# DLRM tower: samples on the partitions for layers 2 and 3, the last two layers finished on the Vector engine, DMA issue spread over two queues and one turn moved earlier

A Trainium2 kernel in raw Bass, reviewed for correctness before it was run.

## The reference

~~~python
import numpy as np
import jax
import jax.numpy as jnp
def _softmax(x, axis=-1):
    return jax.nn.softmax(x, axis=axis)
def _gelu(x):
    return jax.nn.gelu(x, approximate=True)
def _silu(x):
    return jax.nn.silu(x)
def _sigmoid(x):
    return jax.nn.sigmoid(x)
def _layernorm(x, axis=-1, eps=1e-05):
    m = jnp.mean(x, axis=axis, keepdims=True)
    v = jnp.var(x, axis=axis, keepdims=True)
    return (x - m) / jnp.sqrt(v + eps)
def _scatter_add(tgt, idx, src, axis=0):
    return tgt.at[idx].add(src)
def _segment_sum(src, seg, n):
    return jax.ops.segment_sum(src, seg, n)
kernel_name = 'mk_dlrm_tower_d1_rec_r8_4ba464'
def setup_inputs(seed: int=0):
    np.random.seed(seed)
    _w = jnp.asarray
    def _rec_inputs():
        import jax
        import jax.numpy as jnp
        _tk = jax.random.key(seed)
        ids = jnp.stack([jax.random.randint(jax.random.fold_in(_tk, 200 + f), (512,), 0, v, jnp.int32) for f, v in enumerate([125000, 1000, 1250, 1250, 1250, 1000, 1250, 1000, 1250, 1000, 12500, 12500, 1000, 12500, 1250, 1250, 12500, 12500, 1000, 1250, 12500, 1250, 12500, 12500, 1000, 1000])], axis=1)
        tbl_0 = 0.05 * jax.random.normal(jax.random.fold_in(_tk, 500 + 0), (125000, 128), jnp.float32)
        tbl_1 = 0.05 * jax.random.normal(jax.random.fold_in(_tk, 500 + 1), (1000, 128), jnp.float32)
        tbl_2 = 0.05 * jax.random.normal(jax.random.fold_in(_tk, 500 + 2), (1250, 128), jnp.float32)
        tbl_3 = 0.05 * jax.random.normal(jax.random.fold_in(_tk, 500 + 3), (1250, 128), jnp.float32)
        tbl_4 = 0.05 * jax.random.normal(jax.random.fold_in(_tk, 500 + 4), (1250, 128), jnp.float32)
        tbl_5 = 0.05 * jax.random.normal(jax.random.fold_in(_tk, 500 + 5), (1000, 128), jnp.float32)
        tbl_6 = 0.05 * jax.random.normal(jax.random.fold_in(_tk, 500 + 6), (1250, 128), jnp.float32)
        tbl_7 = 0.05 * jax.random.normal(jax.random.fold_in(_tk, 500 + 7), (1000, 128), jnp.float32)
        tbl_8 = 0.05 * jax.random.normal(jax.random.fold_in(_tk, 500 + 8), (1250, 128), jnp.float32)
        tbl_9 = 0.05 * jax.random.normal(jax.random.fold_in(_tk, 500 + 9), (1000, 128), jnp.float32)
        tbl_10 = 0.05 * jax.random.normal(jax.random.fold_in(_tk, 500 + 10), (12500, 128), jnp.float32)
        tbl_11 = 0.05 * jax.random.normal(jax.random.fold_in(_tk, 500 + 11), (12500, 128), jnp.float32)
        tbl_12 = 0.05 * jax.random.normal(jax.random.fold_in(_tk, 500 + 12), (1000, 128), jnp.float32)
        tbl_13 = 0.05 * jax.random.normal(jax.random.fold_in(_tk, 500 + 13), (12500, 128), jnp.float32)
        tbl_14 = 0.05 * jax.random.normal(jax.random.fold_in(_tk, 500 + 14), (1250, 128), jnp.float32)
        tbl_15 = 0.05 * jax.random.normal(jax.random.fold_in(_tk, 500 + 15), (1250, 128), jnp.float32)
        tbl_16 = 0.05 * jax.random.normal(jax.random.fold_in(_tk, 500 + 16), (12500, 128), jnp.float32)
        tbl_17 = 0.05 * jax.random.normal(jax.random.fold_in(_tk, 500 + 17), (12500, 128), jnp.float32)
        tbl_18 = 0.05 * jax.random.normal(jax.random.fold_in(_tk, 500 + 18), (1000, 128), jnp.float32)
        tbl_19 = 0.05 * jax.random.normal(jax.random.fold_in(_tk, 500 + 19), (1250, 128), jnp.float32)
        tbl_20 = 0.05 * jax.random.normal(jax.random.fold_in(_tk, 500 + 20), (12500, 128), jnp.float32)
        tbl_21 = 0.05 * jax.random.normal(jax.random.fold_in(_tk, 500 + 21), (1250, 128), jnp.float32)
        tbl_22 = 0.05 * jax.random.normal(jax.random.fold_in(_tk, 500 + 22), (12500, 128), jnp.float32)
        tbl_23 = 0.05 * jax.random.normal(jax.random.fold_in(_tk, 500 + 23), (12500, 128), jnp.float32)
        tbl_24 = 0.05 * jax.random.normal(jax.random.fold_in(_tk, 500 + 24), (1000, 128), jnp.float32)
        tbl_25 = 0.05 * jax.random.normal(jax.random.fold_in(_tk, 500 + 25), (1000, 128), jnp.float32)
        _rk = jax.random.fold_in(_tk, 7)
        r_dense_x = -0.000514642 + 1.00011 * jax.random.normal(jax.random.fold_in(_rk, 101), (512, 128), jnp.float32)
        W_top1 = 0.0456912 * jax.random.normal(jax.random.fold_in(_tk, 801), (479, 512), jnp.float32)
        W_top2 = 0.0441942 * jax.random.normal(jax.random.fold_in(_tk, 802), (512, 256), jnp.float32)
        W_top3 = 0.0625 * jax.random.normal(jax.random.fold_in(_tk, 803), (256, 1), jnp.float32)
        b_top1 = jnp.zeros((512,), jnp.float32)
        b_top2 = jnp.zeros((256,), jnp.float32)
        return (r_dense_x, ids, tbl_0, tbl_1, tbl_2, tbl_3, tbl_4, tbl_5, tbl_6, tbl_7, tbl_8, tbl_9, tbl_10, tbl_11, tbl_12, tbl_13, tbl_14, tbl_15, tbl_16, tbl_17, tbl_18, tbl_19, tbl_20, tbl_21, tbl_22, tbl_23, tbl_24, tbl_25, W_top1, b_top1, W_top2, b_top2, W_top3)
    r_dense_x, ids, tbl_0, tbl_1, tbl_2, tbl_3, tbl_4, tbl_5, tbl_6, tbl_7, tbl_8, tbl_9, tbl_10, tbl_11, tbl_12, tbl_13, tbl_14, tbl_15, tbl_16, tbl_17, tbl_18, tbl_19, tbl_20, tbl_21, tbl_22, tbl_23, tbl_24, tbl_25, W_top1, b_top1, W_top2, b_top2, W_top3 = _rec_inputs()
    def _L0_rec_setup():
        import jax, jax.numpy as jnp
        import numpy as np
        F = 26
        D = 128
        B = 2048
        _TRIU_I, _TRIU_J = np.triu_indices(F + 1, k=1)
        _TRIU_I = jnp.asarray(_TRIU_I)
        _TRIU_J = jnp.asarray(_TRIU_J)
        key = jax.random.key(seed)
        k1, k2 = jax.random.split(key)
        sparse_x = jax.random.normal(k1, (B, F, D), dtype=jnp.float32)
        dense_x = jax.random.normal(k2, (B, D), dtype=jnp.float32)
        return {'sparse_x': sparse_x, 'dense_x': dense_x}
    _L0_rec_all = _L0_rec_setup()
    _L0_rec_in = {k: v for k, v in _L0_rec_all.items() if k in ()}
    del _L0_rec_all
    return {'r_dense_x': r_dense_x, 'ids': ids, 'tbl_0': tbl_0, 'tbl_1': tbl_1, 'tbl_2': tbl_2, 'tbl_3': tbl_3, 'tbl_4': tbl_4, 'tbl_5': tbl_5, 'tbl_6': tbl_6, 'tbl_7': tbl_7, 'tbl_8': tbl_8, 'tbl_9': tbl_9, 'tbl_10': tbl_10, 'tbl_11': tbl_11, 'tbl_12': tbl_12, 'tbl_13': tbl_13, 'tbl_14': tbl_14, 'tbl_15': tbl_15, 'tbl_16': tbl_16, 'tbl_17': tbl_17, 'tbl_18': tbl_18, 'tbl_19': tbl_19, 'tbl_20': tbl_20, 'tbl_21': tbl_21, 'tbl_22': tbl_22, 'tbl_23': tbl_23, 'tbl_24': tbl_24, 'tbl_25': tbl_25, 'W_top1': W_top1, 'b_top1': b_top1, 'W_top2': W_top2, 'b_top2': b_top2, 'W_top3': W_top3}
def reference(r_dense_x, ids, tbl_0, tbl_1, tbl_2, tbl_3, tbl_4, tbl_5, tbl_6, tbl_7, tbl_8, tbl_9, tbl_10, tbl_11, tbl_12, tbl_13, tbl_14, tbl_15, tbl_16, tbl_17, tbl_18, tbl_19, tbl_20, tbl_21, tbl_22, tbl_23, tbl_24, tbl_25, W_top1, b_top1, W_top2, b_top2, W_top3):
    import jax
    import jax.numpy as jnp
    def _L0_rec_ref(sparse_x, dense_x):
        import jax, jax.numpy as jnp
        import numpy as np
        F = 26
        D = 128
        B = 2048
        _TRIU_I, _TRIU_J = np.triu_indices(F + 1, k=1)
        _TRIU_I = jnp.asarray(_TRIU_I)
        _TRIU_J = jnp.asarray(_TRIU_J)
        combined = jnp.concatenate([sparse_x, dense_x[:, None, :]], axis=1)
        interact = jnp.einsum('bfd,bgd->bfg', combined, combined)
        return interact[:, _TRIU_I, _TRIU_J]
    e = jnp.stack([tbl_0[ids[:, 0]], tbl_1[ids[:, 1]], tbl_2[ids[:, 2]], tbl_3[ids[:, 3]], tbl_4[ids[:, 4]], tbl_5[ids[:, 5]], tbl_6[ids[:, 6]], tbl_7[ids[:, 7]], tbl_8[ids[:, 8]], tbl_9[ids[:, 9]], tbl_10[ids[:, 10]], tbl_11[ids[:, 11]], tbl_12[ids[:, 12]], tbl_13[ids[:, 13]], tbl_14[ids[:, 14]], tbl_15[ids[:, 15]], tbl_16[ids[:, 16]], tbl_17[ids[:, 17]], tbl_18[ids[:, 18]], tbl_19[ids[:, 19]], tbl_20[ids[:, 20]], tbl_21[ids[:, 21]], tbl_22[ids[:, 22]], tbl_23[ids[:, 23]], tbl_24[ids[:, 24]], tbl_25[ids[:, 25]]], axis=1)
    z = _L0_rec_ref(e, r_dense_x)
    z = z.reshape(z.shape[0], -1)
    h = jnp.concatenate([z, r_dense_x], axis=1)
    h = jnp.maximum(h @ W_top1 + b_top1, 0.0)
    h = jnp.maximum(h @ W_top2 + b_top2, 0.0)
    y = h @ W_top3
    return y
_drawn_inputs = setup_inputs
def setup_inputs(seed=0):
    import zlib
    import numpy as np
    out = dict(_drawn_inputs(seed))
    spreads = {'b_top1': (0.0, 0.1), 'b_top2': (0.0, 0.1)}
    factors = {}
    for name, (base, spread) in spreads.items():
        noise = np.random.default_rng([zlib.crc32(name.encode()), seed]).standard_normal(out[name].shape)
        drawn = base * np.exp(spread * noise) if base else spread * noise
        out[name] = jnp.asarray(drawn.astype(out[name].dtype))
    for name, factor in factors.items():
        out[name] = (out[name] * factor).astype(out[name].dtype)
    return out
~~~

## The kernel before

This version passed the check below.

~~~python
from contextlib import ExitStack
import concourse.bass as bass
from concourse import mybir
F32 = mybir.dt.float32
F16 = mybir.dt.float16
BF16 = mybir.dt.bfloat16
U32 = mybir.dt.uint32
I32 = mybir.dt.int32
I16 = mybir.dt.int16
ALU = mybir.AluOpType
ACT = mybir.ActivationFunctionType
P = 128
BATCH = 512
D = 128
TILES = BATCH // P
NTAB = 26
NVEC = NTAB + 1
SLOTS = 32
FIRST = 7
FEW = [(a, g) for g in range(FIRST) for a in range(g)]
QUAD = 4
NCOL = NVEC - FIRST
PART_COLS = NCOL // 4
BATCH_AT = [0, 48, 96, P]
BATCHES = len(BATCH_AT) - 1
SPARE = SLOTS - NVEC
FEW_PER_CHUNK = 4 * SPARE
FEW_CHUNKS = -(-len(FEW) // FEW_PER_CHUNK)
FEW_COLS = (FEW_CHUNKS - 1) * P + SLOTS
FEW_PARTS = 3
FEW_GO = len(FEW) // FEW_PARTS
assert len(FEW) == FEW_PARTS * FEW_GO and FEW_CHUNKS == 2 and len(FEW) - FEW_PER_CHUNK <= SPARE
GRAM_ROWS = SLOTS * (QUAD - 1) + NVEC
H1, H2 = 512, 256
HC1, HC2 = H1 // P, H2 // P
BANK = 512
WARM_UP = 8
RING = 3
HOT = [1, 5, 7, 9, 12, 18, 24]
HOT_ROWS = 1000
HOT_PARTS = 125
CHUNKS = HOT_ROWS // HOT_PARTS
PADDED_ROWS = P * CHUNKS
COLD = [f for f in range(NTAB) if f not in HOT]
GROUP_SIZES = [3, 4, 4, 4, 2, 1, 1]
LATE_HOT = 25
LATE_TILE = 2
SLOT_FIELD = [NTAB] + COLD + HOT
LOOKUPS = HOT + [LATE_HOT]
assert COLD[-1] == LATE_HOT
TURNED = 1 + len(COLD)
GROUPS = [list(range(1 + sum(GROUP_SIZES[:g]), 1 + sum(GROUP_SIZES[:g + 1]))) for g in range(len(GROUP_SIZES))]
assert GROUPS[-1] == [TURNED - 1]
NG = len(GROUPS)
def groups_of(t):
    return NG if t < LATE_TILE else NG - 1
FEW_AFTER = 2
TURNS_AFTER = [[[0, 1], [2, 3], [4, 5], [6]], [[1, 2], [3, 4], [5], []], [[1, 2], [3], [4], [5]]]
EARLY_TURNS = [[], [0], [1], [2, 3], [4, 5, 6], []]
def build(nc, x, x_t, ids, hot_ids_in, hot_tables, tables, w1_pairs, w1_dense, b1, w2, b2, w3, out):
    n_hot = len(HOT)
    n_look = len(LOOKUPS)
    assert all(t.shape[0] == PADDED_ROWS for t in hot_tables)
    with ExitStack() as ctx:
        def sb(name, shape, dt):
            return ctx.enter_context(nc.sbuf_tensor(name, shape, dt))
        def psum(name, shape, dt=F32):
            return ctx.enter_context(nc.psum_tensor(name, shape, dt))
        def sem(name):
            return ctx.enter_context(nc.semaphore(name))
        idx = sb("idx", [P, TILES, NTAB], U32)
        rows = sb("rows", [P, TILES, TURNED, D], F32)
        ident = sb("ident", [P, P], F32)
        XT = sb("XT", [P, BATCH, SLOTS], F32)
        denseT = sb("denseT", [P, BATCH], F32)
        few = sb("few", [P, TILES, FEW_COLS], F32)
        few_prod = sb("few_prod", [P, 2, D], F32)
        PAIRS = sb("PAIRS", [P, PART_COLS, BATCH], F32)
        W1P = sb("W1P", [P, PART_COLS, H1], F32)
        W1D = sb("W1D", [P, H1], F32)
        W2 = sb("W2", [P, HC1, H2], F32)
        W3 = sb("W3", [P, HC2], F32)
        B1 = sb("B1", [P, HC1], F32)
        B2 = sb("B2", [P, HC2], F32)
        h1 = sb("h1", [P, HC1, P], F32)
        h2 = sb("h2", [P, HC2, P], F32)
        y = sb("y", [1, BATCH], F32)
        hot_tab = [sb(f"hot_tab{i}", [P, CHUNKS * D], F32) for i in range(RING)]
        hot_rest = [sb(f"hot_rest{i}", [P, CHUNKS * D], F32) for i in range(2)]
        hot_low = [sb(f"hot_low{i}", [P, CHUNKS * D], BF16) for i in range(2)]
        hot_ids = sb("hot_ids", [P, n_look, BATCH], I16)
        onehot = [sb(f"onehot{i}", [P, CHUNKS, BATCH], BF16) for i in range(2)]
        first_row_i = sb("first_row_i", [P, 1], I32)
        first_row = sb("first_row", [P, 1], F32)
        turn_ps = [psum(f"turn_ps{i}", [P, BANK]) for i in range(2)]
        gram_ps = psum("gram_ps", [P, 4, BANK])
        h1_ps = psum("h1_ps", [P, HC1, P])
        h2_ps = psum("h2_ps", [P, BANK])
        idx_in = sem("idx_in")
        dense_in = sem("dense_in")
        dense_t_in = sem("dense_t_in")
        dense_placed = sem("dense_placed")
        w1_in = sem("w1_in")
        w2_in = sem("w2_in")
        bias_in = sem("bias_in")
        hot_in = [sem(f"hot_in{i}") for i in range(RING)]
        ids_first_in = sem("ids_first_in")
        ids_next_in = sem("ids_next_in")
        ids_rest_in = sem("ids_rest_in")
        gathered = [sem(f"gathered{g}") for g in range(NG)]
        ident_zero = sem("ident_zero")
        ident_ready = sem("ident_ready")
        iota_ready = sem("iota_ready")
        first_row_ready = sem("first_row_ready")
        padding_clear = sem("padding_clear")
        few_cleared = sem("few_cleared")
        rest_ready = sem("rest_ready")
        low_ready = sem("low_ready")
        onehot_ready = sem("onehot_ready")
        turned = sem("turned")
        turn_read = {"act": sem("turn_read_act"), "dve": sem("turn_read_dve")}
        gram_ready = sem("gram_ready")
        few_step = sem("few_step")
        pairs_zero = sem("pairs_zero")
        pairs_act = sem("pairs_act")
        pairs_dve = sem("pairs_dve")
        h1_sum = sem("h1_sum")
        h1_ready = sem("h1_ready")
        h2_sum = sem("h2_sum")
        h2_ready = sem("h2_ready")
        h1_ready_dve = sem("h1_ready_dve")
        h2_ready_dve = sem("h2_ready_dve")
        y_sum = sem("y_sum")
        y_ready = sem("y_ready")
        stored = sem("stored")
        block = ctx.enter_context(nc.Block())
        last_hot = ("hot", n_hot - 1, 1, TILES)
        late_hot = ("hot", n_hot, LATE_TILE, TILES)
        fills = []
        for n in range(n_hot - 1):
            fills += [("hot", n, 0, TILES)] + [("turn", 0, g) for g in EARLY_TURNS[n]]
        fills.append(("hot", n_hot - 1, 0, 1))
        n_first = len(fills)
        for t in range(TILES):
            fills.append(("few", t))
            if t == 0:
                fills.append(last_hot)
            if t < TILES - 1:
                fills += [("turn", t + 1, g) for g in range(groups_of(t + 1))]
            if t == LATE_TILE - 1:
                fills.append(late_hot)
        fill_no = {item: i for i, item in enumerate(fills)}
        reader = ["act" if i < n_first or item in (last_hot, late_hot) or (item[0] == "turn" and item[2] % 2 == 0) else "dve"
                  for i, item in enumerate(fills)]
        few_bank = {t: turn_ps[fill_no[("few", t)] % 2] for t in range(TILES)}
        other_bank = turn_ps[1 - fill_no[("few", TILES - 1)] % 2]
        def fill_bank(i):
            early = [turn_ps[0][:], turn_ps[1][:], gram_ps[:, 0, :], gram_ps[:, 1, :]]
            return early[i % 4] if i < n_first else turn_ps[i % 2][:]
        def bank_before(i):
            if i < n_first:
                return i - 4
            return max([j for j in range(n_first) if j % 4 == i % 2], default=-1) if i - 2 < n_first else i - 2
        def wait_emptied(eng, upto):
            for who in ("act", "dve"):
                count = reader[:upto + 1].count(who)
                if count:
                    eng.wait_ge(turn_read[who], count)
        def fills_for_tile(t):
            return max(i for i, item in enumerate(fills)
                       if (item[2] <= t < item[3] if item[0] == "hot" else item[0] == "turn" and item[1] == t))
        def hot_done(n):
            return max(i for i, item in enumerate(fills) if item[:2] == ("hot", n)) + 1
        def gather_count(g):
            return len(GROUPS[g])
        def load_hot(eng, n):
            if n >= RING:
                eng.wait_ge(turned, hot_done(n - RING))
            eng.dma_start(hot_tab[n % RING][:], hot_tables[n].rearrange("(p c) d -> p (c d)", c=CHUNKS)) \
                .then_inc(hot_in[n % RING], 16)
        @block.sync
        def _(sp):
            sp.dma_start(idx[:], ids).then_inc(idx_in, 16)
            load_hot(sp, 0)
            sp.dma_start(hot_ids[:, 1:3, :], hot_ids_in[:, 1:3, :]).then_inc(ids_next_in, 16)
            load_hot(sp, 1)
            sp.dma_start(rows[:, :, 0, :], x.rearrange("(t p) d -> p t d", p=P)).then_inc(dense_in, 16)
            sp.dma_start(hot_ids[:, 3:n_look, :], hot_ids_in[:, 3:n_look, :]).then_inc(ids_rest_in, 16)
            sp.dma_start(denseT[:], x_t).then_inc(dense_t_in, 16)
            for n in range(2, n_hot - 1):
                load_hot(sp, n)
            sp.dma_start(W1P[:], w1_pairs).then_inc(w1_in, 16)
            sp.dma_start(W1D[:], w1_dense).then_inc(w1_in, 16)
            load_hot(sp, n_hot - 1)
            load_hot(sp, n_hot)
            sp.dma_start(B1[:], b1).then_inc(bias_in, 16)
            sp.dma_start(B2[:], b2).then_inc(bias_in, 16)
            sp.dma_start(W2[:], w2.rearrange("(c p) n -> p c n", p=P)).then_inc(w2_in, 16)
            sp.dma_start(W3[:], w3).then_inc(w2_in, 16)
            sp.wait_ge(y_ready, TILES)
            sp.dma_start(out.rearrange("b o -> o b"), y[:]).then_inc(stored, 16)
            sp.wait_ge(stored, 16)
        @block.gpsimd
        def _(pool):
            pool.wait_ge(ident_zero, 1)
            pool.affine_select(out=ident[:], in_=ident[:], compare_op=ALU.not_equal, fill=1.0, base=0,
                               pattern=[[-1, P]], channel_multiplier=1).then_inc(ident_ready, 1)
            pool.iota(first_row_i[:], pattern=[[1, 1]], base=0, channel_multiplier=-CHUNKS).then_inc(iota_ready, 1)
            nc.gpsimd.memset(few[:], 0.0).then_inc(few_cleared, 1)
            pool.wait_ge(idx_in, 16)
            for t in range(TILES):
                for g in range(groups_of(t)):
                    if t:
                        pool.wait_ge(gathered[g], 16 * gather_count(g) * t)
                    for s in GROUPS[g]:
                        f = SLOT_FIELD[s]
                        pool.indirect_dma_start(
                            rows[:, t, s, :], None, tables[f],
                            bass.IndirectOffsetOnAxis(ap=idx[:, t, f:f + 1], axis=0)) \
                            .then_inc(gathered[g], 16)
        def empty_bank(eng, copy, i):
            eng.wait_ge(turned, i + 1)
            ps = fill_bank(i)
            item = fills[i]
            if item[0] == "hot":
                _, n, a, b = item
                slot = TURNED + n if n < n_hot else TURNED - 1
                copy(XT[:, a * P:b * P, slot], ps[:, 0:(b - a) * P]).then_inc(turn_read[reader[i]], 1)
                return
            _, t, g = item
            s0, n = GROUPS[g][0], len(GROUPS[g])
            here = slice(t * P, (t + 1) * P)
            copy(XT[:, here, s0:s0 + n],
                 ps[:, 0:n * P].rearrange("d (f s) -> d s f", f=n)).then_inc(turn_read[reader[i]], 1)
        def h1_out(t, n):
            if t == TILES - 1:
                return [h1_ps[:, 0, :], gram_ps[:, 2, 0:P], other_bank[:, 0:P], few_bank[t][:, 0:P]][n]
            return h1_ps[:, n, :]
        def h2_out(t, n):
            if t == TILES - 1 and n == 1:
                return gram_ps[:, 3, 0:P]
            return h2_ps[:, n * P:(n + 1) * P]
        def y_out(t):
            return gram_ps[0:1, 1, 0:P] if t == TILES - 1 else h2_ps[0:1, H2:H2 + P]
        def move_pairs(eng, copy, t, i, quads, done):
            eng.wait_ge(gram_ready, BATCHES * t + i + 1)
            fours = (BATCH_AT[i + 1] - BATCH_AT[i]) // (2 * QUAD)
            banks = gram_ps[:, 2 * (i % 2):2 * (i % 2) + 2, 0:fours * QUAD * NCOL]
            b0, b1 = t * P + BATCH_AT[i], t * P + BATCH_AT[i + 1]
            for j in quads:
                for s in range(4):
                    cols = slice(j * NCOL + s * PART_COLS, j * NCOL + (s + 1) * PART_COLS)
                    src = banks[32 * j:32 * j + NVEC].rearrange("a k (q n) -> a k q n", q=fours)[:, :, :, cols]
                    dst = PAIRS[32 * s:32 * s + NVEC, :, b0:b1] \
                        .rearrange("a n (k q j) -> a k q j n", q=fours, j=QUAD)[:, :, :, j, :]
                    last = copy(dst, src)
            last.then_inc(done, 1)
        @block.scalar
        def _(act):
            def copy(dst, src):
                return nc.scalar.copy(dst, src)
            def relu1(t, n):
                nc.scalar.activation(h1[:, n, :], h1_out(t, n), ACT.Relu,
                                     bias=B1[:, n:n + 1]).then_inc(h1_ready, 1)
            def relu2(t, n):
                nc.scalar.activation(h2[:, n, :], h2_out(t, n), ACT.Relu,
                                     bias=B2[:, n:n + 1]).then_inc(h2_ready, 1)
            def keep_y(t):
                act.wait_ge(y_sum, t + 1)
                copy(y[0:1, t * P:(t + 1) * P], y_out(t)).then_inc(y_ready, 1)
            def zero_pairs(a, b):
                zeros = few[:, 0:1, 0:P].broadcast_to([P, b - a, P])
                for c in range(TILES):
                    cols = slice(c * P, (c + 1) * P)
                    last = nc.scalar.activation(PAIRS[:, a:b, cols], zeros, ACT.Identity)
                last.then_inc(pairs_zero, 1)
            act.dma_start(hot_ids[:, 0, :], hot_ids_in[:, 0, :]).then_inc(ids_first_in, 16)
            act.wait_ge(few_cleared, 1)
            zero_pairs(0, PART_COLS // 2)
            zero_pairs(PART_COLS // 2, PART_COLS)
            nc.scalar.activation(XT[:, :, NVEC:SLOTS], few[:, 0:1, 0:SPARE].broadcast_to([P, BATCH, SPARE]),
                                 ACT.Identity).then_inc(padding_clear, 1)
            act.wait_ge(dense_t_in, 16)
            copy(XT[:, :, 0], denseT[:]).then_inc(dense_placed, 1)
            for i in range(n_first):
                empty_bank(act, copy, i)
            def first_layer(t):
                if t == 0:
                    act.wait_ge(bias_in, 32)
                act.wait_ge(h1_sum, t + 1)
                for n in range(HC1):
                    relu1(t, n)
            def second_layer(t):
                act.wait_ge(h2_sum, t + 1)
                for n in range(HC2):
                    relu2(t, n)
            for t in range(TILES):
                for i in range(BATCHES):
                    move_pairs(act, copy, t, i, (0, 1), pairs_act)
                if t == 0:
                    empty_bank(act, copy, fill_no[last_hot])
                else:
                    second_layer(t - 1)
                if t == TILES - 1:
                    break
                for g in range(0, groups_of(t + 1), 2):
                    if t and g == 2:
                        keep_y(t - 1)
                    empty_bank(act, copy, fill_no[("turn", t + 1, g)])
                if t == LATE_TILE - 1:
                    empty_bank(act, copy, fill_no[late_hot])
                first_layer(t)
            for n in (0, 2):
                act.wait_ge(h1_sum, t + n + 1)
                relu1(t, n)
                if n == 0:
                    keep_y(t - 1)
            act.wait_ge(h2_sum, t + 1)
            relu2(t, 0)
            keep_y(t)
        @block.vector
        def _(dve):
            def copy(dst, src):
                return nc.vector.tensor_copy(dst, src)
            def few_pairs(t, part):
                if part == 0:
                    dve.wait_ge(few_cleared, 1)
                    if t == 0:
                        dve.wait_ge(pairs_zero, 2)
                    dve.wait_ge(dense_in, 16)
                for g in range(NG):
                    if GROUPS[g][0] < FIRST:
                        dve.wait_ge(gathered[g], 16 * gather_count(g) * (t + 1))
                for i in range(part * FEW_GO, (part + 1) * FEW_GO):
                    a, g = FEW[i]
                    step = len(FEW) * t + i
                    if step >= 2:
                        dve.wait_ge(few_step, step - 1)
                    col = few_place(i)[1] * P + few_place(i)[0]
                    nc.vector.tensor_tensor_reduce(
                        out=few_prod[:, step % 2, :], in0=rows[:, t, a, :], in1=rows[:, t, g, :], scale=1.0,
                        scalar=0.0, op0=ALU.mult, op1=ALU.add,
                        accum_out=few[:, t, col:col + 1]).then_inc(few_step, 1)
            def add_few(t):
                here = slice(t * P, (t + 1) * P)
                dve.wait_ge(pairs_act, BATCHES * (t + 1))
                dve.wait_ge(pairs_dve, BATCHES * (t + 1))
                dve.wait_ge(turned, fill_no[("few", t)] + 1)
                nc.vector.tensor_tensor(PAIRS[:, 0, here], PAIRS[:, 0, here], few_bank[t][:, 0:P], ALU.add)
                nc.vector.tensor_tensor(PAIRS[0:SLOTS, 1, here], PAIRS[0:SLOTS, 1, here],
                                        few_bank[t][0:SLOTS, P:2 * P], ALU.add).then_inc(turn_read["dve"], 1)
            def relu_dve(t, n):
                dve.wait_ge(h1_sum, t + n + 1)
                nc.vector.tensor_scalar(h1[:, n, :], h1_out(t, n), B1[:, n:n + 1], 0.0,
                                        ALU.add, ALU.max).then_inc(h1_ready_dve, 1)
            def relu_last(t):
                dve.wait_ge(h2_sum, t + 2)
                nc.vector.tensor_scalar(h2[:, 1, :], h2_out(t, 1), B2[:, 1:2], 0.0,
                                        ALU.add, ALU.max).then_inc(h2_ready_dve, 1)
            nc.vector.memset(ident[:], 0.0).then_inc(ident_zero, 1)
            dve.wait_ge(iota_ready, 1)
            copy(first_row[:], first_row_i[:]).then_inc(first_row_ready, 1)
            def prepare_table(n, samples):
                b = n % 2
                part = slice(0, HOT_PARTS)
                tab = hot_tab[n % RING][part, :]
                if n >= 2:
                    dve.wait_ge(turned, hot_done(n - 2))
                dve.wait_ge([ids_first_in, ids_next_in, ids_next_in, ids_rest_in][min(n, 3)], 16)
                for k in range(CHUNKS):
                    nc.vector.tensor_scalar(onehot[b][part, k, samples], hot_ids[part, n, samples],
                                            first_row[part, 0:1], float(k),
                                            ALU.add, ALU.is_equal).then_inc(onehot_ready, 1)
                dve.wait_ge(hot_in[n % RING], 16 * (n // RING + 1))
                high = tab.bitcast(BF16)[:, 1::2]
                nc.vector.tensor_tensor(hot_rest[b][part, :], tab, high, ALU.subtract).then_inc(rest_ready, 1)
                dve.wait_ge(rest_ready, n + 1)
                mid = hot_rest[b][part, :].bitcast(BF16)[:, 1::2]
                nc.vector.tensor_tensor(hot_low[b][part, :], hot_rest[b][part, :], mid,
                                        ALU.subtract).then_inc(low_ready, 1)
            dve.wait_ge(first_row_ready, 1)
            for n in range(n_hot):
                prepare_table(n, slice(0, BATCH))
            for part in range(FEW_PARTS):
                few_pairs(0, part)
            for t in range(TILES):
                for i in range(BATCHES):
                    move_pairs(dve, copy, t, i, (2, 3), pairs_dve)
                add_few(t)
                if t == TILES - 1:
                    break
                for part in range(FEW_PARTS):
                    few_pairs(t + 1, part)
                    empty_bank(dve, copy, fill_no[("turn", t + 1, 2 * part + 1)])
                if t == LATE_TILE - 2:
                    prepare_table(n_hot, slice(LATE_TILE * P, BATCH))
            dve.wait_ge(bias_in, 32)
            relu_dve(t, 1)
            relu_dve(t, 3)
            relu_last(t)
        @block.tensor
        def _(pe):
            pe.wait_ge(ident_ready, 1)
            for _ in range(WARM_UP):
                nc.tensor.matmul(h2_ps[:, 0:P], ident[:], ident[:], start=True, stop=True)
            def bank_free(i):
                if bank_before(i) >= 0:
                    wait_emptied(pe, bank_before(i))
            def fill(item):
                i = fill_no[item]
                ps = fill_bank(i)
                bank_free(i)
                if item[0] == "hot":
                    _, n, lo, hi = item
                    b = n % 2
                    ps = ps[:, 0:(hi - lo) * P]
                    part = slice(0, HOT_PARTS)
                    words = [hot_tab[n % RING][part, :].bitcast(BF16), hot_rest[b][part, :].bitcast(BF16)]
                    pe.wait_ge(hot_in[n % RING], 16 * (n // RING + 1))
                    for which in range(3):
                        if which == 1:
                            pe.wait_ge(rest_ready, n + 1)
                        if which == 2:
                            pe.wait_ge(low_ready, n + 1)
                        for k in range(CHUNKS):
                            if which == 0:
                                pe.wait_ge(onehot_ready, CHUNKS * n + k + 1)
                            if which < 2:
                                w = words[which][:, 2 * k * D + 1:2 * (k + 1) * D:2]
                            else:
                                w = hot_low[b][part, k * D:(k + 1) * D]
                            last = nc.tensor.matmul(ps, w, onehot[b][part, k, lo * P:hi * P],
                                                    start=(which == 0 and k == 0), stop=(which == 2 and k == CHUNKS - 1))
                    last.then_inc(turned, 1)
                    return
                _, t, g = item
                pe.wait_ge(gathered[g], 16 * gather_count(g) * (t + 1))
                for k, s in enumerate(GROUPS[g]):
                    last = nc.tensor.transpose(ps[:, k * P:(k + 1) * P], rows[:, t, s, :], ident[:])
                last.then_inc(turned, 1)
            def turn_few(t):
                i = fill_no[("few", t)]
                bank_free(i)
                pe.wait_ge(few_step, len(FEW) * (t + 1))
                nc.tensor.transpose(few_bank[t][:, 0:P], few[:, t, 0:P], ident[:])
                nc.tensor.transpose(few_bank[t][0:SLOTS, P:2 * P], few[:, t, P:FEW_COLS], ident[:]).then_inc(turned, 1)
            def gram(t, i):
                if i == 0:
                    wait_emptied(pe, max(n_first - 1, fills_for_tile(t)))
                b = BATCHES * t + i
                if b >= 2:
                    pe.wait_ge(pairs_act, b - 1)
                    pe.wait_ge(pairs_dve, b - 1)
                fours = (BATCH_AT[i + 1] - BATCH_AT[i]) // (2 * QUAD)
                for q in range(2 * fours):
                    s0 = t * P + BATCH_AT[i] + q * QUAD
                    four = XT[:, s0:s0 + QUAD, :]
                    o = (q % fours) * QUAD * NCOL
                    last = nc.tensor.matmul(gram_ps[0:GRAM_ROWS, 2 * (i % 2) + q // fours, o:o + QUAD * NCOL],
                                            four.rearrange("d s f -> d (s f)")[:, 0:GRAM_ROWS], four[:, :, FIRST:NVEC],
                                            start=True, stop=True)
                last.then_inc(gram_ready, 1)
            def layer1_dense(t, n):
                nc.tensor.matmul(h1_out(t, n), W1D[:, n * P:(n + 1) * P], denseT[:, t * P:(t + 1) * P],
                                 start=True, stop=False)
            def layer1_pairs(t, n):
                order = list(range(FEW_CHUNKS, PART_COLS)) + list(range(FEW_CHUNKS))
                for k in order:
                    if n == 0 and k == order[0]:
                        pe.wait_ge(pairs_act, BATCHES * (t + 1))
                        pe.wait_ge(pairs_dve, BATCHES * (t + 1))
                    if n == 0 and k == 0:
                        wait_emptied(pe, fill_no[("few", t)])
                    last = nc.tensor.matmul(h1_out(t, n), W1P[:, k, n * P:(n + 1) * P], PAIRS[:, k, t * P:(t + 1) * P],
                                            start=False, stop=(k == order[-1]))
                if t == TILES - 1 or n == HC1 - 1:
                    last.then_inc(h1_sum, 1)
            def layer2(t):
                if t:
                    pe.wait_ge(y_ready, t)
                final = t == TILES - 1
                order = [(n, k) for n in range(HC2) for k in range(HC1)]
                if final:
                    order = [(n, k) for k in range(HC1) for n in range(HC2)]
                for n, k in order:
                    if n == 0 and final and k % 2:
                        pe.wait_ge(h1_ready_dve, k // 2 + 1)
                    elif n == 0:
                        pe.wait_ge(h1_ready, HC1 * t + (k // 2 if final else k) + 1)
                    last = nc.tensor.matmul(h2_out(t, n), W2[:, k, n * P:(n + 1) * P],
                                            h1[:, k, :], start=(k == 0), stop=(k == HC1 - 1))
                    if k == HC1 - 1 and (final or n == HC2 - 1):
                        last.then_inc(h2_sum, 1)
            def layer3(t):
                final = t == TILES - 1
                for k in range(HC2):
                    if final and k == 1:
                        pe.wait_ge(h2_ready_dve, 1)
                    elif k == 0:
                        pe.wait_ge(h2_ready, HC2 * t + (1 if final else HC2))
                    last = nc.tensor.matmul(y_out(t), W3[:, k:k + 1], h2[:, k, :],
                                            start=(k == 0), stop=(k == HC2 - 1))
                last.then_inc(y_sum, 1)
            for item in fills[:n_first]:
                fill(item)
            pe.wait_ge(padding_clear, 1)
            pe.wait_ge(dense_placed, 1)
            for t in range(TILES):
                if t:
                    turn_few(t)
                for i in range(BATCHES):
                    gram(t, i)
                    if t == 0 and i == FEW_AFTER:
                        turn_few(t)
                if t == 0:
                    fill(last_hot)
                    pe.wait_ge(w1_in, 32)
                else:
                    if t == 1:
                        pe.wait_ge(w2_in, 32)
                    layer2(t - 1)
                if t == TILES - 1:
                    break
                if t:
                    fill(("turn", t + 1, 0))
                    pe.wait_ge(h1_ready, HC1 * t)
                for n in range(HC1):
                    layer1_dense(t, n)
                    layer1_pairs(t, n)
                    if t and n == 0:
                        layer3(t - 1)
                    for g in TURNS_AFTER[t][n]:
                        fill(("turn", t + 1, g))
                    if t == LATE_TILE - 1 and n == HC1 - 2:
                        fill(late_hot)
            pe.wait_ge(pairs_act, BATCHES * (t + 1) - 1)
            pe.wait_ge(pairs_dve, BATCHES * (t + 1) - 1)
            for n in range(HC1 - 1):
                layer1_dense(t, n)
            for n in range(HC1):
                if n == HC1 - 1:
                    layer1_dense(t, n)
                layer1_pairs(t, n)
                if n == 0:
                    layer3(t - 1)
            layer2(t)
            layer3(t)
def few_place(i):
    chunk, i = divmod(i, FEW_PER_CHUNK)
    quadrant, row = divmod(i, SPARE)
    return SLOTS * quadrant + NVEC + row, chunk
def pair_rows():
    rows = []
    slot = {f: s for s, f in enumerate(SLOT_FIELD)}
    n = 0
    for i in range(NVEC):
        for j in range(i + 1, NVEC):
            a, g = sorted((slot[i], slot[j]))
            if g < FIRST:
                rows.append((*few_place(FEW.index((a, g))), n))
            else:
                s, k = divmod(g - FIRST, PART_COLS)
                rows.append((32 * s + a, k, n))
            n += 1
    return rows, n
def kernel(**inputs):
    import numpy as _np
    import concourse.bacc as _bacc
    from concourse import mybir as _mybir
    from concourse.bass_utils import run_bass_kernel_spmd as _run
    nc = _bacc.Bacc("TRN2", target_bir_lowering=False, num_devices=1)
    arrays, args = {}, {}
    def give(name, a):
        a = _np.ascontiguousarray(a)
        arrays[f"in_{name}_dram"] = a
        args[name] = nc.dram_tensor(f"in_{name}_dram", a.shape, _mybir.dt.from_np(a.dtype), kind="ExternalInput").ap()
        return args[name]
    x = give("r_dense_x", inputs["r_dense_x"])
    x_t = give("x_t", _np.asarray(inputs["r_dense_x"]).T)
    ids = give("ids", _np.asarray(inputs["ids"]).reshape(TILES, P, NTAB).transpose(1, 0, 2).view(_np.uint32))
    hot_ids = _np.ascontiguousarray(_np.asarray(inputs["ids"]).T[LOOKUPS]).view(_np.int16)[:, ::2]
    hot_ids = give("hot_ids", _np.broadcast_to(hot_ids, (P, *hot_ids.shape)))
    tables = [give(f"tbl_{f}", inputs[f"tbl_{f}"]) for f in range(NTAB)]
    fill_up = _np.zeros((PADDED_ROWS - HOT_ROWS, D), _np.float32)
    hot_tables = [give(f"hot_{f}", _np.concatenate([_np.asarray(inputs[f"tbl_{f}"]), fill_up])) for f in LOOKUPS]
    w1 = _np.asarray(inputs["W_top1"])
    where, n_pairs = pair_rows()
    p, k, r = (_np.array(c) for c in zip(*where))
    w1_pairs = _np.zeros((P, PART_COLS, H1), w1.dtype)
    w1_pairs[p, k] = w1[r]
    w1p = give("w1_pairs", w1_pairs)
    w1d = give("w1_dense", w1[n_pairs:])
    b1 = give("b_top1", _np.asarray(inputs["b_top1"]).reshape(HC1, P).T)
    w2 = give("W_top2", inputs["W_top2"])
    b2 = give("b_top2", _np.asarray(inputs["b_top2"]).reshape(HC2, P).T)
    w3 = give("W_top3", _np.asarray(inputs["W_top3"]).reshape(HC2, P).T)
    out = nc.dram_tensor("out_0_dram", (BATCH, 1), _mybir.dt.float32, kind="ExternalOutput").ap()
    build(nc, x, x_t, ids, hot_ids, hot_tables, tables, w1p, w1d, b1, w2, b2, w3, out)
    r = _run(nc, [arrays], core_ids=[0])
    return r.results[0]["out_0_dram"]
~~~

## The change

Layer 2 now uses `h1` as the stationary operand, so samples land on partitions. Bias, relu and the dot product with `W_top3` become two Vector instructions per tile, and the layer 3 matmuls and their Scalar-engine work disappear. The batch is renumbered so that sample `p * TILES + t` sits on partition p of tile t, which makes the input and output DMAs contiguous per partition. Table loads after the first three move to the Scalar queue, the weights wait until table 4 has been used, and the first transpose group of tile 1 is filled before the first gram.

~~~diff
--- before.py
+++ after.py
@@ -28,12 +28,13 @@
 FEW_CHUNKS = -(-len(FEW) // FEW_PER_CHUNK)
 FEW_COLS = (FEW_CHUNKS - 1) * P + SLOTS
 FEW_PARTS = 3
 FEW_GO = len(FEW) // FEW_PARTS
+ALONE = 3
 assert len(FEW) == FEW_PARTS * FEW_GO and FEW_CHUNKS == 2 and len(FEW) - FEW_PER_CHUNK <= SPARE
 GRAM_ROWS = SLOTS * (QUAD - 1) + NVEC
 H1, H2 = 512, 256
-HC1, HC2 = H1 // P, H2 // P
+HC1 = H1 // P
 BANK = 512
 WARM_UP = 8
 RING = 3
 HOT = [1, 5, 7, 9, 12, 18, 24]
@@ -54,9 +55,10 @@
 NG = len(GROUPS)
 def groups_of(t):
     return NG if t < LATE_TILE else NG - 1
 FEW_AFTER = 2
-TURNS_AFTER = [[[0, 1], [2, 3], [4, 5], [6]], [[1, 2], [3, 4], [5], []], [[1, 2], [3], [4], [5]]]
+TURNS_AFTER = [[[1], [2, 3], [4, 5], [6]], [[1, 2], [3, 4], [5], []], [[1, 2], [3], [4], [5]]]
+ORDER = [None, range(NG), range(NG - 1), [0] + [g for after in TURNS_AFTER[2] for g in after]]
 EARLY_TURNS = [[], [0], [1], [2, 3], [4, 5, 6], []]
 def build(nc, x, x_t, ids, hot_ids_in, hot_tables, tables, w1_pairs, w1_dense, b1, w2, b2, w3, out):
     n_hot = len(HOT)
     n_look = len(LOOKUPS)
@@ -78,14 +80,15 @@
         PAIRS = sb("PAIRS", [P, PART_COLS, BATCH], F32)
         W1P = sb("W1P", [P, PART_COLS, H1], F32)
         W1D = sb("W1D", [P, H1], F32)
         W2 = sb("W2", [P, HC1, H2], F32)
-        W3 = sb("W3", [P, HC2], F32)
+        W3 = sb("W3", [P, H2], F32)
         B1 = sb("B1", [P, HC1], F32)
-        B2 = sb("B2", [P, HC2], F32)
+        B2 = sb("B2", [P, H2], F32)
         h1 = sb("h1", [P, HC1, P], F32)
-        h2 = sb("h2", [P, HC2, P], F32)
-        y = sb("y", [1, BATCH], F32)
+        h2 = sb("h2", [P, H2], F32)
+        h2_prod = sb("h2_prod", [P, H2], F32)
+        y = sb("y", [P, TILES], F32)
         hot_tab = [sb(f"hot_tab{i}", [P, CHUNKS * D], F32) for i in range(RING)]
         hot_rest = [sb(f"hot_rest{i}", [P, CHUNKS * D], F32) for i in range(2)]
         hot_low = [sb(f"hot_low{i}", [P, CHUNKS * D], BF16) for i in range(2)]
         hot_ids = sb("hot_ids", [P, n_look, BATCH], I16)
@@ -102,8 +105,9 @@
         dense_placed = sem("dense_placed")
         w1_in = sem("w1_in")
         w2_in = sem("w2_in")
         bias_in = sem("bias_in")
+        w3_in = sem("w3_in")
         hot_in = [sem(f"hot_in{i}") for i in range(RING)]
         ids_first_in = sem("ids_first_in")
         ids_next_in = sem("ids_next_in")
         ids_rest_in = sem("ids_rest_in")
@@ -126,12 +130,10 @@
         pairs_dve = sem("pairs_dve")
         h1_sum = sem("h1_sum")
         h1_ready = sem("h1_ready")
         h2_sum = sem("h2_sum")
-        h2_ready = sem("h2_ready")
+        h2_biased = sem("h2_biased")
         h1_ready_dve = sem("h1_ready_dve")
-        h2_ready_dve = sem("h2_ready_dve")
-        y_sum = sem("y_sum")
         y_ready = sem("y_ready")
         stored = sem("stored")
         block = ctx.enter_context(nc.Block())
         last_hot = ("hot", n_hot - 1, 1, TILES)
@@ -140,14 +142,15 @@
         for n in range(n_hot - 1):
             fills += [("hot", n, 0, TILES)] + [("turn", 0, g) for g in EARLY_TURNS[n]]
         fills.append(("hot", n_hot - 1, 0, 1))
         n_first = len(fills)
+        fills.append(("turn", 1, 0))
         for t in range(TILES):
             fills.append(("few", t))
             if t == 0:
                 fills.append(last_hot)
             if t < TILES - 1:
-                fills += [("turn", t + 1, g) for g in range(groups_of(t + 1))]
+                fills += [("turn", t + 1, g) for g in ORDER[t + 1] if t or g]
             if t == LATE_TILE - 1:
                 fills.append(late_hot)
         fill_no = {item: i for i, item in enumerate(fills)}
         reader = ["act" if i < n_first or item in (last_hot, late_hot) or (item[0] == "turn" and item[2] % 2 == 0) else "dve"
@@ -179,27 +182,24 @@
             eng.dma_start(hot_tab[n % RING][:], hot_tables[n].rearrange("(p c) d -> p (c d)", c=CHUNKS)) \
                 .then_inc(hot_in[n % RING], 16)
         @block.sync
         def _(sp):
-            sp.dma_start(idx[:], ids).then_inc(idx_in, 16)
             load_hot(sp, 0)
             sp.dma_start(hot_ids[:, 1:3, :], hot_ids_in[:, 1:3, :]).then_inc(ids_next_in, 16)
             load_hot(sp, 1)
-            sp.dma_start(rows[:, :, 0, :], x.rearrange("(t p) d -> p t d", p=P)).then_inc(dense_in, 16)
+            sp.dma_start(rows[:, :, 0, :], x.rearrange("(p t) d -> p t d", t=TILES)).then_inc(dense_in, 16)
             sp.dma_start(hot_ids[:, 3:n_look, :], hot_ids_in[:, 3:n_look, :]).then_inc(ids_rest_in, 16)
             sp.dma_start(denseT[:], x_t).then_inc(dense_t_in, 16)
-            for n in range(2, n_hot - 1):
-                load_hot(sp, n)
+            load_hot(sp, 2)
+            sp.wait_ge(turned, hot_done(4))
             sp.dma_start(W1P[:], w1_pairs).then_inc(w1_in, 16)
             sp.dma_start(W1D[:], w1_dense).then_inc(w1_in, 16)
-            load_hot(sp, n_hot - 1)
-            load_hot(sp, n_hot)
             sp.dma_start(B1[:], b1).then_inc(bias_in, 16)
-            sp.dma_start(B2[:], b2).then_inc(bias_in, 16)
+            sp.dma_start(B2[:], b2).then_inc(w3_in, 16)
             sp.dma_start(W2[:], w2.rearrange("(c p) n -> p c n", p=P)).then_inc(w2_in, 16)
-            sp.dma_start(W3[:], w3).then_inc(w2_in, 16)
+            sp.dma_start(W3[:], w3).then_inc(w3_in, 16)
             sp.wait_ge(y_ready, TILES)
-            sp.dma_start(out.rearrange("b o -> o b"), y[:]).then_inc(stored, 16)
+            sp.dma_start(out.rearrange("(p t) o -> p (t o)", t=TILES), y[:]).then_inc(stored, 16)
             sp.wait_ge(stored, 16)
         @block.gpsimd
         def _(pool):
             pool.wait_ge(ident_zero, 1)
@@ -235,14 +235,8 @@
         def h1_out(t, n):
             if t == TILES - 1:
                 return [h1_ps[:, 0, :], gram_ps[:, 2, 0:P], other_bank[:, 0:P], few_bank[t][:, 0:P]][n]
             return h1_ps[:, n, :]
-        def h2_out(t, n):
-            if t == TILES - 1 and n == 1:
-                return gram_ps[:, 3, 0:P]
-            return h2_ps[:, n * P:(n + 1) * P]
-        def y_out(t):
-            return gram_ps[0:1, 1, 0:P] if t == TILES - 1 else h2_ps[0:1, H2:H2 + P]
         def move_pairs(eng, copy, t, i, quads, done):
             eng.wait_ge(gram_ready, BATCHES * t + i + 1)
             fours = (BATCH_AT[i + 1] - BATCH_AT[i]) // (2 * QUAD)
             banks = gram_ps[:, 2 * (i % 2):2 * (i % 2) + 2, 0:fours * QUAD * NCOL]
@@ -261,20 +255,15 @@
                 return nc.scalar.copy(dst, src)
             def relu1(t, n):
                 nc.scalar.activation(h1[:, n, :], h1_out(t, n), ACT.Relu,
                                      bias=B1[:, n:n + 1]).then_inc(h1_ready, 1)
-            def relu2(t, n):
-                nc.scalar.activation(h2[:, n, :], h2_out(t, n), ACT.Relu,
-                                     bias=B2[:, n:n + 1]).then_inc(h2_ready, 1)
-            def keep_y(t):
-                act.wait_ge(y_sum, t + 1)
-                copy(y[0:1, t * P:(t + 1) * P], y_out(t)).then_inc(y_ready, 1)
             def zero_pairs(a, b):
                 zeros = few[:, 0:1, 0:P].broadcast_to([P, b - a, P])
                 for c in range(TILES):
                     cols = slice(c * P, (c + 1) * P)
                     last = nc.scalar.activation(PAIRS[:, a:b, cols], zeros, ACT.Identity)
                 last.then_inc(pairs_zero, 1)
+            act.dma_start(idx[:], ids).then_inc(idx_in, 16)
             act.dma_start(hot_ids[:, 0, :], hot_ids_in[:, 0, :]).then_inc(ids_first_in, 16)
             act.wait_ge(few_cleared, 1)
             zero_pairs(0, PART_COLS // 2)
             zero_pairs(PART_COLS // 2, PART_COLS)
@@ -283,42 +272,32 @@
             act.wait_ge(dense_t_in, 16)
             copy(XT[:, :, 0], denseT[:]).then_inc(dense_placed, 1)
             for i in range(n_first):
                 empty_bank(act, copy, i)
+                if fills[i][0] == "hot" and RING <= fills[i][1] + RING < n_look:
+                    load_hot(act, fills[i][1] + RING)
             def first_layer(t):
                 if t == 0:
-                    act.wait_ge(bias_in, 32)
+                    act.wait_ge(bias_in, 16)
                 act.wait_ge(h1_sum, t + 1)
                 for n in range(HC1):
                     relu1(t, n)
-            def second_layer(t):
-                act.wait_ge(h2_sum, t + 1)
-                for n in range(HC2):
-                    relu2(t, n)
+            empty_bank(act, copy, fill_no[("turn", 1, 0)])
             for t in range(TILES):
                 for i in range(BATCHES):
                     move_pairs(act, copy, t, i, (0, 1), pairs_act)
                 if t == 0:
                     empty_bank(act, copy, fill_no[last_hot])
-                else:
-                    second_layer(t - 1)
                 if t == TILES - 1:
                     break
-                for g in range(0, groups_of(t + 1), 2):
-                    if t and g == 2:
-                        keep_y(t - 1)
+                for g in range(0 if t else 2, groups_of(t + 1), 2):
                     empty_bank(act, copy, fill_no[("turn", t + 1, g)])
                 if t == LATE_TILE - 1:
                     empty_bank(act, copy, fill_no[late_hot])
                 first_layer(t)
             for n in (0, 2):
                 act.wait_ge(h1_sum, t + n + 1)
                 relu1(t, n)
-                if n == 0:
-                    keep_y(t - 1)
-            act.wait_ge(h2_sum, t + 1)
-            relu2(t, 0)
-            keep_y(t)
         @block.vector
         def _(dve):
             def copy(dst, src):
                 return nc.vector.tensor_copy(dst, src)
@@ -333,9 +312,11 @@
                         dve.wait_ge(gathered[g], 16 * gather_count(g) * (t + 1))
                 for i in range(part * FEW_GO, (part + 1) * FEW_GO):
                     a, g = FEW[i]
                     step = len(FEW) * t + i
-                    if step >= 2:
+                    if step and step % ALONE == 0:
+                        dve.wait_ge(few_step, step)
+                    elif step >= 2:
                         dve.wait_ge(few_step, step - 1)
                     col = few_place(i)[1] * P + few_place(i)[0]
                     nc.vector.tensor_tensor_reduce(
                         out=few_prod[:, step % 2, :], in0=rows[:, t, a, :], in1=rows[:, t, g, :], scale=1.0,
@@ -352,12 +333,18 @@
             def relu_dve(t, n):
                 dve.wait_ge(h1_sum, t + n + 1)
                 nc.vector.tensor_scalar(h1[:, n, :], h1_out(t, n), B1[:, n:n + 1], 0.0,
                                         ALU.add, ALU.max).then_inc(h1_ready_dve, 1)
-            def relu_last(t):
-                dve.wait_ge(h2_sum, t + 2)
-                nc.vector.tensor_scalar(h2[:, 1, :], h2_out(t, 1), B2[:, 1:2], 0.0,
-                                        ALU.add, ALU.max).then_inc(h2_ready_dve, 1)
+            def finish(t):
+                dve.wait_ge(h2_sum, t + 1)
+                if t:
+                    dve.wait_ge(y_ready, t)
+                else:
+                    dve.wait_ge(w3_in, 32)
+                nc.vector.tensor_tensor(h2[:], h2_ps[:, 0:H2], B2[:], ALU.add).then_inc(h2_biased, 1)
+                dve.wait_ge(h2_biased, t + 1)
+                nc.vector.scalar_tensor_tensor(h2_prod[:], h2[:], 0.0, W3[:], ALU.max, ALU.mult,
+                                               accum_out=y[:, t:t + 1]).then_inc(y_ready, 1)
             nc.vector.memset(ident[:], 0.0).then_inc(ident_zero, 1)
             dve.wait_ge(iota_ready, 1)
             copy(first_row[:], first_row_i[:]).then_inc(first_row_ready, 1)
             def prepare_table(n, samples):
@@ -386,19 +373,21 @@
             for t in range(TILES):
                 for i in range(BATCHES):
                     move_pairs(dve, copy, t, i, (2, 3), pairs_dve)
                 add_few(t)
+                if t:
+                    finish(t - 1)
                 if t == TILES - 1:
                     break
                 for part in range(FEW_PARTS):
                     few_pairs(t + 1, part)
                     empty_bank(dve, copy, fill_no[("turn", t + 1, 2 * part + 1)])
                 if t == LATE_TILE - 2:
                     prepare_table(n_hot, slice(LATE_TILE * P, BATCH))
-            dve.wait_ge(bias_in, 32)
+            dve.wait_ge(bias_in, 16)
             relu_dve(t, 1)
             relu_dve(t, 3)
-            relu_last(t)
+            finish(t)
         @block.tensor
         def _(pe):
             pe.wait_ge(ident_ready, 1)
             for _ in range(WARM_UP):
@@ -477,33 +466,18 @@
                     last.then_inc(h1_sum, 1)
             def layer2(t):
                 if t:
                     pe.wait_ge(y_ready, t)
-                final = t == TILES - 1
-                order = [(n, k) for n in range(HC2) for k in range(HC1)]
-                if final:
-                    order = [(n, k) for k in range(HC1) for n in range(HC2)]
-                for n, k in order:
-                    if n == 0 and final and k % 2:
+                for k in range(HC1):
+                    if t == TILES - 1 and k % 2:
                         pe.wait_ge(h1_ready_dve, k // 2 + 1)
-                    elif n == 0:
-                        pe.wait_ge(h1_ready, HC1 * t + (k // 2 if final else k) + 1)
-                    last = nc.tensor.matmul(h2_out(t, n), W2[:, k, n * P:(n + 1) * P],
-                                            h1[:, k, :], start=(k == 0), stop=(k == HC1 - 1))
-                    if k == HC1 - 1 and (final or n == HC2 - 1):
-                        last.then_inc(h2_sum, 1)
-            def layer3(t):
-                final = t == TILES - 1
-                for k in range(HC2):
-                    if final and k == 1:
-                        pe.wait_ge(h2_ready_dve, 1)
-                    elif k == 0:
-                        pe.wait_ge(h2_ready, HC2 * t + (1 if final else HC2))
-                    last = nc.tensor.matmul(y_out(t), W3[:, k:k + 1], h2[:, k, :],
-                                            start=(k == 0), stop=(k == HC2 - 1))
-                last.then_inc(y_sum, 1)
+                    else:
+                        pe.wait_ge(h1_ready, HC1 * t + (k // 2 if t == TILES - 1 else k) + 1)
+                    last = nc.tensor.matmul(h2_ps[:, 0:H2], h1[:, k, :], W2[:, k, :], start=(k == 0), stop=(k == HC1 - 1))
+                last.then_inc(h2_sum, 1)
             for item in fills[:n_first]:
                 fill(item)
+            fill(("turn", 1, 0))
             pe.wait_ge(padding_clear, 1)
             pe.wait_ge(dense_placed, 1)
             for t in range(TILES):
                 if t:
@@ -516,9 +490,9 @@
                     fill(last_hot)
                     pe.wait_ge(w1_in, 32)
                 else:
                     if t == 1:
-                        pe.wait_ge(w2_in, 32)
+                        pe.wait_ge(w2_in, 16)
                     layer2(t - 1)
                 if t == TILES - 1:
                     break
                 if t:
@@ -526,10 +500,8 @@
                     pe.wait_ge(h1_ready, HC1 * t)
                 for n in range(HC1):
                     layer1_dense(t, n)
                     layer1_pairs(t, n)
-                    if t and n == 0:
-                        layer3(t - 1)
                     for g in TURNS_AFTER[t][n]:
                         fill(("turn", t + 1, g))
                     if t == LATE_TILE - 1 and n == HC1 - 2:
                         fill(late_hot)
@@ -540,12 +512,9 @@
             for n in range(HC1):
                 if n == HC1 - 1:
                     layer1_dense(t, n)
                 layer1_pairs(t, n)
-                if n == 0:
-                    layer3(t - 1)
             layer2(t)
-            layer3(t)
 def few_place(i):
     chunk, i = divmod(i, FEW_PER_CHUNK)
     quadrant, row = divmod(i, SPARE)
     return SLOTS * quadrant + NVEC + row, chunk
@@ -575,11 +544,12 @@
         arrays[f"in_{name}_dram"] = a
         args[name] = nc.dram_tensor(f"in_{name}_dram", a.shape, _mybir.dt.from_np(a.dtype), kind="ExternalInput").ap()
         return args[name]
     x = give("r_dense_x", inputs["r_dense_x"])
-    x_t = give("x_t", _np.asarray(inputs["r_dense_x"]).T)
-    ids = give("ids", _np.asarray(inputs["ids"]).reshape(TILES, P, NTAB).transpose(1, 0, 2).view(_np.uint32))
-    hot_ids = _np.ascontiguousarray(_np.asarray(inputs["ids"]).T[LOOKUPS]).view(_np.int16)[:, ::2]
+    x_t = give("x_t", _np.asarray(inputs["r_dense_x"]).reshape(P, TILES, D).transpose(2, 1, 0).reshape(D, BATCH))
+    by_tile = _np.asarray(inputs["ids"]).reshape(P, TILES, NTAB)
+    ids = give("ids", by_tile.view(_np.uint32))
+    hot_ids = _np.ascontiguousarray(by_tile.transpose(2, 1, 0)[LOOKUPS]).view(_np.int16)[..., ::2].reshape(len(LOOKUPS), BATCH)
     hot_ids = give("hot_ids", _np.broadcast_to(hot_ids, (P, *hot_ids.shape)))
     tables = [give(f"tbl_{f}", inputs[f"tbl_{f}"]) for f in range(NTAB)]
     fill_up = _np.zeros((PADDED_ROWS - HOT_ROWS, D), _np.float32)
     hot_tables = [give(f"hot_{f}", _np.concatenate([_np.asarray(inputs[f"tbl_{f}"]), fill_up])) for f in LOOKUPS]
@@ -591,10 +561,10 @@
     w1p = give("w1_pairs", w1_pairs)
     w1d = give("w1_dense", w1[n_pairs:])
     b1 = give("b_top1", _np.asarray(inputs["b_top1"]).reshape(HC1, P).T)
     w2 = give("W_top2", inputs["W_top2"])
-    b2 = give("b_top2", _np.asarray(inputs["b_top2"]).reshape(HC2, P).T)
-    w3 = give("W_top3", _np.asarray(inputs["W_top3"]).reshape(HC2, P).T)
+    b2 = give("b_top2", _np.broadcast_to(_np.asarray(inputs["b_top2"]), (P, H2)))
+    w3 = give("W_top3", _np.broadcast_to(_np.asarray(inputs["W_top3"]).reshape(H2), (P, H2)))
     out = nc.dram_tensor("out_0_dram", (BATCH, 1), _mybir.dt.float32, kind="ExternalOutput").ap()
     build(nc, x, x_t, ids, hot_ids, hot_tables, tables, w1p, w1d, b1, w2, b2, w3, out)
     r = _run(nc, [arrays], core_ids=[0])
     return r.results[0]["out_0_dram"]
~~~

## The check

The check is the build for the chip, then a run in the instruction-level simulator with its race detector on. The run must end, and the outputs must be finite and agree with the reference within bounds. The ways it can end:

A. it passes
B. a data race: two accesses to the same memory (SBUF, PSUM or DRAM) that nothing orders, a PSUM bank conflict among them
C. a semaphore race: a wait that different increments can meet, or an increment or clear that is not ordered with a wait and can change what the wait sees
D. deadlock or hang: instructions wait on each other for ever, whether the build finds the cycle, the simulator stops, or the run times out
E. NaN or inf turns up in an output or on the way
F. wrong values: finite, but they differ from the reference by more than the check allows
G. a read of memory that was never written or still holds another tile's data, or an access out of bounds
H. the build refuses the kernel: no space, an operand or instruction that the hardware rules do not allow, or a check of the builder such as low-precision accumulation
I. the chip stops the program with an error

## The review, before the run

**Fill order and PSUM banks.** This is the riskiest area, because `wait_emptied` counts reads by position in `fills`.
- There are 14 early fills (0–13). `("turn", 1, 0)` is 14, few0 15, `last_hot` 16, turns (1,1..6) 17–22, few1 23, turns (2,0..5) 24–29, `late_hot` 30, few2 31, turns (3,0..5) 32–37 and few3 38.
- PE issues them in exactly that order, with `TURNS_AFTER[0]` now starting at `[1]`.
- ACT empties 0–14, 16, 18, 20, 22, 24, 26, 28, 30, 32, 34, 36. `range(0 if t else 2, ...)` skips the group already taken.
- DVE empties 15, 17, 19, 21, 23, 25, 27, 29, 31, 33, 35, 37, 38. Both sequences rise, so counts and positions agree.
- Fill 14 uses `turn_ps[0]` and waits for fill 12. few0 uses `turn_ps[1]` and waits for 13. `last_hot` waits for 14, which ACT empties before its first `move_pairs`.
- few3 keeps its even number, so `other_bank` and `few_bank[3]` are unchanged.
- Emptying 14 writes `XT[:, 128:256, 1:4]` while gram(0) reads samples 0–127. These are disjoint.

**h2_ps, h2, h2_prod, y.**
- `layer2(t)` waits `y_ready >= t`, so `finish(t-1)` has read the bank.
- `finish(t)` waits `h2_sum >= t + 1`, and PE now increments that once per tile.
- The second Vector instruction waits `h2_biased >= t + 1`. The next tile's add waits `y_ready >= t`, which covers reuse of `h2` and `h2_prod`.
- SP stores `y` after `y_ready >= 4`, and there are four increments.

**h1.**
- ACT no longer waits on `h2_sum`, but `relu1(t)` waits `h1_sum`. That increment comes from a matmul after `layer2(t-1)` in PE order; the Trainium skill's "TensorE: Matmul & The Clock Gate" says matmuls complete in program order.
- In the last tile `h1_sum` takes 4, 5, 6, 7. ACT waits for 4 and 6, DVE for 5 and 7.
- `layer2(3)` waits `h1_ready` 13 and 14 and `h1_ready_dve` 1 and 2. All of these are reached.

**Deadlock.** `finish(t-1)` follows `add_few(t)` on DVE and needs `layer2(t-1)`, which PE issues after gram(t). Once `W2` is loaded, `layer2(t-1)` needs only `finish(t-2)` and ACT's `first_layer(t-1)`. Nothing points back. Fill 14 needs only tile 1 gathers and ACT's emptying of fill 12, and the pool never waits on PE.

**Table ring.**
- ACT issues loads 3–7 after emptying tables 0–4. `load_hot` waits `turned` at the same count.
- That fill waited for `rest_ready` and `low_ready`, so DVE has also finished reading `hot_tab`.
- Successive increments of each `hot_in` are ordered through this chain although they come from two queues.
- SP's `hot_done(4)` is 9 and does not depend on the weights.

**DMA semaphores.** `bias_in` carries only B1 (16), `w2_in` only W2 (16), and `w3_in` carries B2 and W3 (32). Every wait names the full total.

**ALONE.** Waiting `few_step >= step` at every third step is stricter than before. The other steps keep the two-buffer rule on `few_prod`.

**Layout.**
- `rows`, `ids`, `x_t` and `hot_ids` all map column `t * P + p` to sample `4p + t`. The output `"(p t) o -> p (t o)"` inverts that.
- The int16 view is taken on a contiguous copy, then `[..., ::2]` keeps the low halves. Ids stay below 1000.

**Layer 2 shapes.** `h1[:, k, :]` is 128×128 and `W2[:, k, :]` is 128×256. The output is 256 fp32 columns, within one bank. `B2` and `W3` are broadcast over the partitions on the host.

**Space.** SBUF comes to about 191 KiB per partition, below the roughly 208 KiB usable in the skill's "SBUF — State Buffer".

**Numerics.** The bias, relu and dot product stay in fp32.

**Least trusted place.** `scalar_tensor_tensor(..., ALU.max, ALU.mult, accum_out=y[:, t:t+1])` is new here. It must accept `accum_out`, overwrite it, and reduce by addition and not by `op1`. The earlier kernel uses `accum_out` only on `tensor_tensor_reduce`, which names its reduction. The plain reading of the call is a sum, and no line contradicts it.

Chances: A 0.87, B 0.03, C 0.01, D 0.02, E 0.01, F 0.03, G 0.01, H 0.02, I 0.00.

Forecast: A.

## The result

The version passed the check. It also gave the right result on a Trainium2 chip.

## Why

The version passed the check and gave the right result on a chip. No variant with a part left out is shown, so every "would have" below is derived from the code and marked not run.

**Fill order.** One list, `fills`, drives bank choice, the `turned` counts and the `turn_read` counts, so PE, ACT and DVE must follow it.
- There are 14 early fills, numbers 0 to 13. The new line `fills.append(("turn", 1, 0))` gives this group number 14, which makes few 0 number 15 and `last_hot` number 16. Numbers from 17 on are what they were.
- PE calls `fill(("turn", 1, 0))` right after the early fills, and `TURNS_AFTER[0]` no longer holds group 0. ACT empties the group before its first `move_pairs`, and `range(0 if t else 2, ...)` keeps it from being emptied twice.
- Fill 14 lands in `turn_ps[0]`; `bank_before` makes it wait for fill 12.
- Slip (not run): move the PE call and leave the list. The group would keep number 16, with few 0 at 14. In PE's code the early `fill` stands before `turn_few(0)`. That fill would wait for fill 14 to be emptied by DVE's `add_few(0)`, which waits for PE's later `turn_few(0)`. PE would wait on its own later instruction.

**`h2_ps`, `h2`, `h2_prod`.** In PE's program `layer2(t)` opens with `pe.wait_ge(y_ready, t)`, so the bank is read out before it is overwritten. DVE's `finish(t)` waits `h2_sum` for `t + 1`, and PE now increments it once per tile, on the last matmul.
- Between the two Vector instructions stands `dve.wait_ge(h2_biased, t + 1)`. The skill page "VectorE: DVE Perf Modes" reports that a Vector result read by the next Vector instruction can be stale on trn2, and that a semaphore between them removes this.
- Slip (not run): without that wait, the second instruction could read old `h2`, which is a race.

**`h1` reuse.** ACT no longer waits on `h2_sum` before rewriting `h1`. `relu1(t)` still waits on `h1_sum`, whose increment sits on a layer 1 matmul that PE issues after `layer2(t-1)`. In the last tile the four increments take `h1_sum` to 4, 5, 6 and 7, and relu n waits for 4 + n.

**Table ring on two queues.** ACT issues loads 3 to 7, each after emptying the table that held the slot. `load_hot` waits on `turned` for that table's fill. The fill had itself waited for `rest_ready`, so DVE was done reading the slot. SP's `sp.wait_ge(turned, hot_done(4))` is a wait for 9, which needs tables 3 and 4 from ACT and no weights, so there is no cycle.

**Split DMA semaphores.** `bias_in` now carries only B1 and `w2_in` only W2, and every wait on either is for 16. B2 and W3 share `w3_in`, awaited at 32. A `bias_in` wait left at 32 would never have been met (not run).

**Renumbered batch.** `rows` and `ids` put sample `4p + t` on partition p of tile t, `x_t` and `hot_ids` put it in column `t * P + p`, and the store `"(p t) o -> p (t o)"` undoes it. One array left in the old order would have mixed samples and given finite wrong values (not run).

**`scalar_tensor_tensor` with `accum_out`.** `y` is never cleared and each column is written once. Matching outputs in the simulator and on the chip show that the accumulator output sums the products. The simulator, which fills unwritten memory with NaN, also shows that it overwrites its target; the chip run shows that only if `y` did not happen to hold zeros.

What is not settled: whether each wait is needed, what `ALONE` gains, and how large the margin to the bounds is.

## On a chip

A simulator pass leaves open whether the chip's accumulator output of `scalar_tensor_tensor` and its real engine timing agree with the simulator's model. Here a chip run also gave the right result, which closes the first for these inputs, save that `y` may have held zeros beforehand; a right chip result does not show that no ordering is loose, since a race may stay silent. That a missing wait between two dependent Vector instructions can give stale data on trn2 rests on the page quoted above, and that matmuls complete in program order rests on the page the review names; the rest rests on the code and the reported runs.

## The review in hindsight

The forecast was right. The deciding step was numbering `fills` from 0 to 38 and comparing that list with the order in which PE fills and in which ACT and DVE empty: "PE issues them in exactly that order". That closed a change that could have stalled three engines at once.

The second useful step was noticing that the dropped `h2_sum` wait on ACT is replaced by `h1_sum`, through PE's program order.

The review named `accum_out=y[:, t:t+1]` as the least trusted place and accepted the "plain reading of the call" because "no line contradicts it". That was an assumption, since no printed code or page states how this call reduces. The runs confirmed it. The review rightly left a few chances in a hundred on wrong values.

## What to carry to other kernels

When one list decides bank, semaphore count and reader for several engines, number it after any move and compare it with each engine's program order. When a wait is deleted together with the work it guarded, look for the other wait that still protects the buffer, as `h1_sum` does for `h1` here. When one semaphore is split into several, add up each one's increments against every wait. Keep a semaphore between a Vector instruction and the next one that reads its result.
